# PSUM bank reassignment for the first pass, two pair banks in every pass, and a reordered Vector turn

A Trainium2 kernel in raw Bass, reviewed for correctness before it was run.

## The reference

~~~python
import numpy as np
import jax
import jax.numpy as jnp
def _softmax(x, axis=-1):
    return jax.nn.softmax(x, axis=axis)
def _gelu(x):
    return jax.nn.gelu(x, approximate=True)
def _silu(x):
    return jax.nn.silu(x)
def _sigmoid(x):
    return jax.nn.sigmoid(x)
def _layernorm(x, axis=-1, eps=1e-05):
    m = jnp.mean(x, axis=axis, keepdims=True)
    v = jnp.var(x, axis=axis, keepdims=True)
    return (x - m) / jnp.sqrt(v + eps)
def _scatter_add(tgt, idx, src, axis=0):
    return tgt.at[idx].add(src)
def _segment_sum(src, seg, n):
    return jax.ops.segment_sum(src, seg, n)
kernel_name = 'mk_gnn_resnorm_d2_gnn_r8_7d9b43'
def setup_inputs(seed: int=0):
    np.random.seed(seed)
    _w = jnp.asarray
    def _rec_inputs():
        import jax
        import jax.numpy as jnp
        _gk = jax.random.key(seed)
        x = 0.0001712 + 1 * jax.random.normal(jax.random.fold_in(_gk, 1), (12500, 16), jnp.float32)
        src = jax.random.randint(jax.random.fold_in(_gk, 2), (400000,), 0, 12500, jnp.int32)
        dst = jax.random.randint(jax.random.fold_in(_gk, 3), (400000,), 0, 12500, jnp.int32)
        _o = jnp.argsort(dst, stable=True)
        src = src[_o]
        dst = dst[_o]
        return (x, src, dst)
    x, src, dst = _rec_inputs()
    def _L0_gnn_setup():
        import jax, jax.numpy as jnp
        import numpy as np
        STALK_DIM = 16
        N_NODES = 6250
        N_EDGES = 50000
        HIDDEN = 64
        key = jax.random.key(seed)
        k1, k2, k3, k4 = jax.random.split(key, 4)
        d = STALK_DIM
        x = jax.random.normal(k1, (N_NODES, d), dtype=jnp.float32)
        edge_index = jax.random.randint(k2, (2, N_EDGES), 0, N_NODES, dtype=jnp.int64)
        W1 = jax.random.normal(k3, (HIDDEN, 2 * d), dtype=jnp.float32) * (1.0 / np.sqrt(2 * d))
        b1 = jnp.zeros((HIDDEN,), dtype=jnp.float32)
        W2 = jax.random.normal(k4, (d, HIDDEN), dtype=jnp.float32) * (1.0 / np.sqrt(HIDDEN))
        b2 = jnp.zeros((d,), dtype=jnp.float32)
        return {'x': x, 'edge_index': edge_index, 'W1': W1, 'b1': b1, 'W2': W2, 'b2': b2}
    _L0_gnn_all = _L0_gnn_setup()
    _L0_gnn_in = {k: v for k, v in _L0_gnn_all.items() if k in ('W1', 'b1', 'W2', 'b2')}
    del _L0_gnn_all
    def _L1_gnn_setup():
        import jax, jax.numpy as jnp
        import numpy as np
        key = jax.random.key(seed)
        k1, k2, k3, k4 = jax.random.split(key, 4)
        N, E, D = (12500, 400000, 16)
        x = jax.random.normal(k1, (N, D), dtype=jnp.float32)
        edge_index = jax.random.randint(k2, (2, E), 0, N, dtype=jnp.int64)
        s = 1.0 / np.sqrt(D)
        W1 = jax.random.normal(k3, (D, 16), dtype=jnp.float32) * s
        b1 = jnp.zeros((16,), dtype=jnp.float32)
        W2 = jax.random.normal(k4, (16, 16), dtype=jnp.float32) * s
        b2 = jnp.zeros((16,), dtype=jnp.float32)
        return {'x': x, 'edge_index': edge_index, 'W1': W1, 'b1': b1, 'W2': W2, 'b2': b2}
    _L1_gnn_all = _L1_gnn_setup()
    _L1_gnn_in = {k: v for k, v in _L1_gnn_all.items() if k in ('W1', 'b1', 'W2', 'b2')}
    del _L1_gnn_all
    return {'x': x, 'src': src, 'dst': dst, 'L0_gnn_W1': _L0_gnn_in['W1'], 'L0_gnn_b1': _L0_gnn_in['b1'], 'L0_gnn_W2': _L0_gnn_in['W2'], 'L0_gnn_b2': _L0_gnn_in['b2'], 'L1_gnn_W1': _L1_gnn_in['W1'], 'L1_gnn_b1': _L1_gnn_in['b1'], 'L1_gnn_W2': _L1_gnn_in['W2'], 'L1_gnn_b2': _L1_gnn_in['b2']}
def reference(x, src, dst, L0_gnn_W1, L0_gnn_b1, L0_gnn_W2, L0_gnn_b2, L1_gnn_W1, L1_gnn_b1, L1_gnn_W2, L1_gnn_b2):
    import jax
    import jax.numpy as jnp
    def _L0_gnn_ref(x, edge_index, W1, b1, W2, b2):
        import jax, jax.numpy as jnp
        import numpy as np
        STALK_DIM = 16
        N_NODES = 6250
        N_EDGES = 50000
        HIDDEN = 64
        d = x.shape[1]
        n = x.shape[0]
        src, dst = (edge_index[0], edge_index[1])
        xs, xd = (x[src], x[dst])
        def reflection(a, b):
            h = jax.nn.relu(jnp.concatenate([a, b], axis=1) @ W1.T + b1)
            return h @ W2.T + b2
        def householder(v):
            vn = v / jnp.maximum(jnp.linalg.norm(v, axis=1, keepdims=True), 1e-12)
            return jnp.eye(d, dtype=v.dtype)[None] - 2.0 * vn[:, :, None] * vn[:, None, :]
        F_s = householder(reflection(xs, xd))
        F_d = householder(reflection(xd, xs))
        L_sd = -jnp.einsum('eki,ekj->eij', F_s, F_d)
        ones_e = jnp.ones(src.shape[0], dtype=x.dtype)
        deg = jnp.zeros(n, dtype=x.dtype).at[src].add(ones_e).at[dst].add(ones_e)
        deg_inv_sqrt = 1.0 / jnp.sqrt(jnp.maximum(deg, 1e-05))
        coef = deg_inv_sqrt[src] * deg_inv_sqrt[dst]
        msg_s = coef[:, None] * jnp.einsum('eij,ej->ei', L_sd, xd)
        msg_d = coef[:, None] * jnp.einsum('eji,ej->ei', L_sd, xs)
        out = x - jnp.zeros_like(x).at[src].add(msg_s) - jnp.zeros_like(x).at[dst].add(msg_d)
        return jax.nn.relu(out)
    def _L1_gnn_ref(x, edge_index, W1, b1, W2, b2):
        import jax, jax.numpy as jnp
        import numpy as np
        N = x.shape[0]
        loop = jnp.arange(N, dtype=edge_index.dtype)
        row = jnp.concatenate([edge_index[0], loop])
        col = jnp.concatenate([edge_index[1], loop])
        deg = jax.ops.segment_sum(jnp.ones_like(col, dtype=x.dtype), col, num_segments=N)
        dinv = jnp.where(deg > 0, jax.lax.rsqrt(deg), 0.0)
        norm = dinv[row] * dinv[col]
        def gcn_conv(h, W, b):
            hw = h @ W
            msg = hw[row] * norm[:, None]
            agg = jax.ops.segment_sum(msg, col, num_segments=N)
            return agg + b
        h = jnp.tanh(gcn_conv(x, W1, b1))
        h = jnp.tanh(gcn_conv(h, W2, b2))
        return h
    edge_index = jnp.stack([src, dst])
    x = _layernorm(x + _L0_gnn_ref(x, edge_index, L0_gnn_W1, L0_gnn_b1, L0_gnn_W2, L0_gnn_b2), axis=-1)
    x = _layernorm(x + _L1_gnn_ref(x, edge_index, L1_gnn_W1, L1_gnn_b1, L1_gnn_W2, L1_gnn_b2), axis=-1)
    return x
_drawn_inputs = setup_inputs
def setup_inputs(seed=0):
    import zlib
    import numpy as np
    out = dict(_drawn_inputs(seed))
    spreads = {'L0_gnn_b1': (0.0, 0.8),
     'L0_gnn_b2': (0.0, 0.53),
     'L1_gnn_b1': (0.0, 0.1),
     'L1_gnn_b2': (0.0, 0.1)}
    factors = {}
    for name, (base, spread) in spreads.items():
        noise = np.random.default_rng([zlib.crc32(name.encode()), seed]).standard_normal(out[name].shape)
        drawn = base * np.exp(spread * noise) if base else spread * noise
        out[name] = jnp.asarray(drawn.astype(out[name].dtype))
    for name, factor in factors.items():
        out[name] = (out[name] * factor).astype(out[name].dtype)
    return out
~~~

## The kernel before

This version passed the check below.

Parts that the change does not touch are left out, as marked.

~~~python
import numpy as np
import concourse.bass as bass
import concourse.mybir as mybir
from contextlib import ExitStack
def ceil_div(a, b):
    return -(-a // b)
def gnn_kernel(nc, x, src, dst, mlp_w1, mlp_b1, mlp_w2, mlp_b2, gcn_w1, gcn_b1, gcn_w2, gcn_b2, out):
    F32, I32, BF16, F16 = mybir.dt.float32, mybir.dt.int32, mybir.dt.bfloat16, mybir.dt.float16
    ALU, ACT, AX = mybir.AluOpType, mybir.ActivationFunctionType, mybir.AxisListType
    P = 128
    N, D = x.shape
    E = src.shape[0]
    HID = mlp_w1.shape[0]
    EP = E // P
    T = 25
    GROUPS = EP // T
    SLOTS = 4
    STEP = T * SLOTS
    ITERS = GROUPS // SLOTS
    TP = 8
    TD = T - TP
    QUAD, QUADS, PAIRS = 4, TP // 4, TP // 2
    CHUNK = EP // 25
    assert EP * P == E and GROUPS * T == EP and ITERS * SLOTS + 1 == GROUPS
    assert 2 * HID == P and 2 * D == 32 and EP % 25 == 0
    BANKS = (1, 2, 2)
    BATCH = 5
    BATCHES = T // BATCH
    BANK = 512
    SUBS = ceil_div(T, BANK // P)
    PARTS = [range(j * T // SUBS, (j + 1) * T // SUBS) for j in range(SUBS)]
    assert all(len(c) * P <= BANK for c in PARTS)
    NB = ceil_div(N, P)
    PER = P // D
    NG = ceil_div(NB, PER)
    NBP = NG * PER
    NPAD = NB * P
    TAIL = N - (NB - 1) * P
    KT = PER
    NQ = NBP // KT
    R = D + 1
    COPIES = BATCH
    SKIP = 1 << 14
    FAR = 1 << 20
    assert SKIP >= NPAD and FAR >= E
    LN_EPS, DEG_MIN, NORM_MIN = 1e-5, 1e-5, 1e-24
    ctx = ExitStack()
    with ctx:
        ctx.enter_context(nc.allow_non_contiguous_dma(reason="small transposed weights"))
        def sb(name, shape, dt=F32):
            return ctx.enter_context(nc.sbuf_tensor(name, shape, dt))
        def sem(name):
            return ctx.enter_context(nc.semaphore(name))
        def sems(name):
            return [sem(f"{name}{k}") for k in range(SLOTS)]
        def dram(name, shape):
            return nc.dram_tensor(name, shape, F32, kind="Internal").ap()
# ... lines 58 to 72 left out
        HOT_WORDS = QUADS * KT * QUAD * P // 2
        early = sb("early", [P, HOT_WORDS])
        hot = early[:, :].bitcast(BF16).rearrange("p (q c e) -> p q c e", q=QUADS, c=KT)
        zeros = early[:, 0:CHUNK * R]
        iota_lo = early[:, CHUNK * R + 1:CHUNK * R + 1 + P * T // 2].bitcast(BF16).rearrange("p (j t) -> p j t", t=T)
# ... lines 78 to 98 left out
        WORDS = 2 * EP + T * P + T * NB + 64
# ... lines 100 to 112 left out
        for _ in range(5):
            pairs.append(shared[:, at:at + T * 2 * D].rearrange("p (t s c) -> p t s c", t=T, s=2))
            at += T * 2 * D
        refl, xw, prod, mirrored, msgs = pairs
        dots = shared[:, at:at + 2 * T].rearrange("p (t s) -> p t s", s=2)
        scale2 = shared[:, at + 2 * T:at + 4 * T].rearrange("p (t s) -> p t s", s=2)
        late = shared[:, at + 4 * T:at + 5 * T]
        at += 5 * T
        PW = (0, R, R + D, R + 2 * D)
# ... lines 122 to 137 left out
        put_i = sb("put_i", [P, SLOTS, T], I32)
        xsd = sb("xsd", [P, SLOTS, T, 2 * R])
        first_tab = sb("first_tab", [P, R])
        xd_in = sb("xd_in", [P, SLOTS, T, R])
        rows = xd_in[:, :, :, :].rearrange("p k t c -> p (k t c)")[:, 0:SLOTS * T * D].rearrange(
            "p (k t c) -> p k t c", k=SLOTS, t=T)
        xt = sb("xt", [2 * D, BANK])
        hid = sb("hid", [P, BANK])
        node_x = sb("node_x", [P, NBP, D])
        node_tab = sb("node_tab", [P, NBP, R + 1])
# ... lines 148 to 156 left out
        end_i = sb("end_i", [P, NB], I32)
        has_in = sb("has_in", [P, NB])
        dinv = sb("dinv", [P, NB])
        dis = sb("dis", [P, NB])
        st = [sb(f"st{i}", [P, NB]) for i in range(4)]
        last_hi = sb("last_hi", [P, NB])
        last_lo = sb("last_lo", [P, P])
        last_row = sb("last_row", [P, D])
        ps = ctx.enter_context(nc.psum_tensor("ps", [P, 8 * BANK], F32))
        ps_xt = ps[0:2 * D, 0:BANK]
        ps_eq = ps[:, BANK:2 * BANK].rearrange("p (t e) -> p t e", e=P)
        ps_h = ps[:, 2 * BANK:3 * BANK]
        ps_mg = ps[:, 3 * BANK:3 * BANK + T * R].rearrange("p (t c) -> p t c", c=R)
        ps_v = ps[:, 4 * BANK:4 * BANK + T * 2 * D].rearrange("p (t c) -> p t c", c=2 * D)
        ps_low = ps[:, 6 * BANK:7 * BANK]
        ps_pair = [ps[:, 7 * BANK:8 * BANK], ps[:, 0:BANK]]
        assert T * R <= BANK and T * 2 * D <= 2 * BANK and 2 * NQ * R <= BANK and QUAD * P == BANK
        ps_cnt = [ps[:, e * BANK:e * BANK + NB] for e in range(2)]
        ps_pre, ps_tot = ps[:, 2 * BANK:2 * BANK + NB], ps[:, 3 * BANK:3 * BANK + NB]
        ps_span = ps[:, 0:NB * D]
        ps_nt = ps[:, 0:NG * P]
        ps_nh = ps[:, 4 * BANK:4 * BANK + NG * P]
        edges_cleared, edges_loaded = sem("edges_cleared"), sem("edges_loaded")
        weights_cleared, weights_loaded = sem("weights_cleared"), sem("weights_loaded")
        node_cleared, node_loaded = sem("node_cleared"), sem("node_loaded")
        zeros_ready, dram_cleared = sem("zeros_ready"), sem("dram_cleared")
        consts_ready, pool_made = sem("consts_ready"), sem("pool_made")
        hot_ready, hot_free, counted = sem("hot_ready"), sem("hot_free"), sem("counted")
        prefix_in, prefix_out = sem("prefix_in"), sem("prefix_out")
        sqrt_in, sqrt_out = sem("sqrt_in"), sem("sqrt_out")
# ... lines 187 to 201 left out
        low_ready = [sem(f"low_ready{l}") for l in range(3)]
        low_copied = [sem(f"low_copied{l}") for l in range(3)]
        slot_hot = [sem(f"slot_hot{l}") for l in range(3)]
        pair_ready = [sem(f"pair_ready{l}") for l in range(3)]
        pair_free = [sem(f"pair_free{l}") for l in range(3)]
        picked = [sem(f"picked{l}") for l in range(3)]
        merge_ready, merged_ready = sem("merge_ready"), sem("merged_ready")
        scattered = sems("scattered")
        acc_loaded = sem("acc_loaded")
# ... lines 211 to 222 left out
        def _(sp):
            sp.wait_ge(edges_cleared, 1)
            sp.dma_start(src_i[:, 0:EP], src_v).then_inc(edges_loaded, 16)
            sp.dma_start(dst_i, dst_v).then_inc(edges_loaded, 16)
            sp.dma_start(prev_last[1:P, :], dst_v[0:P - 1, EP - 1:EP]).then_inc(edges_loaded, 16)
            sp.dma_start(next_first[0:P - 1, :], dst_v[1:P, 0:1]).then_inc(edges_loaded, 16)
            sp.wait_ge(node_cleared, 1)
            sp.dma_start(node_x[:, 0:NB - 1, :], x[0:(NB - 1) * P, :].rearrange(by_lo, l=P)).then_inc(node_loaded, 16)
            sp.dma_start(node_x[0:TAIL, NB - 1, :], x[(NB - 1) * P:N, :]).then_inc(node_loaded, 16)
            sp.wait_ge(table_ready[0], 1)
            sp.dma_start(table0.rearrange(by_lo, l=P), node_tab[:, 0:NB, 0:R]).then_inc(table_stored[0], 16)
            sp.wait_ge(starts_put, 16 * NB)
            for k in range(SLOTS):
                sp.dma_start(xd_in[:, k], xd_v[:, k * T:(k + 1) * T, :]).then_inc(xd_loaded[k], 16)
                sp.sem_inc(sums_stored[0][k], 16)
            def load_rows(i, k):
                sp.wait_ge(xd_spread, i * SLOTS + (k + 1))
                sp.dma_start(xd_in[:, k], xd_v[:, bass.ds(i * STEP + (STEP + k * T), T), :]).then_inc(xd_loaded[k], 16)
            def store_sums(l, i, k):
                sp.wait_ge(sums_ready[l], i * SLOTS + (k + 1))
                sp.dma_start(runsum_v[l][:, bass.ds(i * STEP + k * T, T), :], sums[:, k]).then_inc(sums_stored[l][k], 16)
            with sp.Fori(0, ITERS - 1) as i:
                for k in range(SLOTS):
                    load_rows(i, k)
                    store_sums(0, i, k)
            load_rows(ITERS - 1, 0)
            for k in range(SLOTS):
                store_sums(0, ITERS - 1, k)
            store_sums(0, ITERS, 0)
            sp.wait_ge(merged_ready, GROUPS)
            for b in range(SLOTS):
                sp.wait_ge(scattered[b], 16 * T * (ITERS + (b == 0)))
            for c in range(COPIES):
                sp.dma_start(acc_in[c], src_sums[c].rearrange(by_lo, l=P)).then_inc(acc_loaded, 16)
            for l in (1, 2):
                sp.wait_ge(table_ready[l], 1)
                sp.dma_start(tables[l - 1].rearrange(by_lo, l=P), node_t[:, 0:NB, :]).then_inc(table_stored[l], 16)
                for k in range(SLOTS):
                    sp.sem_inc(sums_stored[l][k], 16)
                with sp.Fori(0, ITERS) as i:
                    for k in range(SLOTS):
                        store_sums(l, i, k)
                store_sums(l, ITERS, 0)
            sp.wait_ge(out_ready, 1)
            sp.dma_start(out[0:(NB - 1) * P, :].rearrange(by_lo, l=P), agg[:, 0:NB - 1, :]).then_inc(out_stored, 16)
            sp.dma_start(out[(NB - 1) * P:N, :], agg[0:TAIL, NB - 1, :]).then_inc(out_stored, 16)
            sp.wait_ge(out_stored, 32)
        @block.gpsimd
        def _(pool):
# ... lines 272 to 285 left out
            pool.affine_select(out=before[:, :], in_=before[:, :], compare_op=ALU.is_gt, fill=0.0,
                               base=0, pattern=[[1, P]], channel_multiplier=-1).then_inc(consts_ready, 1)
            def hold(semaphore, value):
                pool.wait_ge(semaphore, value)
                pool.sem_inc(pool_turn, 1)
            def gather(into, table, index):
                return pool.indirect_dma_start(out=into, out_offset=None, in_=table,
# ... lines 293 to 299 left out
                ).then_inc(starts_put, 16)
            gather(first_tab[:, :], table0, first_i[:, :]).then_inc(first_row, 16)
            def gather_sources(k, j):
                for t in range(j * TD // BATCHES, (j + 1) * TD // BATCHES):
                    gather(xsd[:, k, t, 0:R], table0, idx[:, k, t:t + 1]).then_inc(gathered[0][k], 16)
            def scatter_messages(k, j):
                for t in range(j * BATCH, (j + 1) * BATCH):
                    pool.indirect_dma_start(
                        out=src_sums[t % COPIES], out_offset=bass.IndirectOffsetOnAxis(put_i[:, k, t:t + 1], 0),
                        in_=merged[:, k, t, :], in_offset=None, bounds_check=NPAD - 1, oob_is_err=False,
                        compute_op=ALU.add).then_inc(scattered[k], 16)
            LAG = SLOTS - 1
            def scatter_batch(i, b, j):
                if j == 0:
                    hold(merged_ready, i * SLOTS + (b + 1))
                    if b > 0:
                        hold(scattered[b - 1], i * (16 * T) + 16 * T)
                    elif not isinstance(i, int) or i > 0:
                        hold(scattered[SLOTS - 1], i * (16 * T))
                else:
                    hold(scattered[b], i * (16 * T) + 16 * BATCH * j)
                scatter_messages(b, j)
            for k in range(LAG):
                pool.wait_ge(idx_ready[0], k + 1)
                for j in range(BATCHES):
                    gather_sources(k, j)
            def gather_and_scatter(i, k, b_i, b):
                hold(idx_ready[0], i * SLOTS + (k + 1))
                for j in range(BATCHES):
                    gather_sources(k, j)
# ... lines 330 to 345 left out
            for l in (1, 2):
                pool.wait_ge(table_stored[l], 16)
                def gather_rows(i, k):
                    hold(idx_ready[l], i * SLOTS + (k + 1))
                    for t in range(TD):
                        gather(rows[:, k, t, :], tables[l - 1], idx[:, k, t:t + 1]).then_inc(gathered[l][k], 16)
# ... lines 352 to 357 left out
        def _(act):
# ... lines 359 to 386 left out
            def copy_low(l, n):
                act.wait_ge(low_ready[l], n)
                act.activation(low_row[:, :], ps_low, ACT.Copy).then_inc(low_copied[l], 1)
            def turn(g, second, first):
                for j, cols in enumerate(PARTS):
# ... lines 392 to 394 left out
                    if j == 1 and second:
                        copy_low(0, g * QUADS + 2 * QUADS)
                    if j == SUBS - 1 and first:
                        copy_low(0, g * QUADS + (2 * QUADS + 1))
                    act.wait_ge(h_ready, g * SUBS + (j + 1))
                    act.activation(hid[:, 0:w], ps_h[:, 0:w], ACT.Relu, bias=b1c[:, :]).then_inc(h_done, 1)
            for n in range(QUADS + 1):
                copy_low(0, n + 1)
            with act.Fori(0, GROUPS - 2) as g:
                turn(g, True, True)
            turn(GROUPS - 2, True, False)
            turn(GROUPS - 1, False, False)
            root(3)
            for l in (1, 2):
                act.wait_ge(nt_ready, l)
                for c in range(0, NG * P, BANK):
                    e = min(c + BANK, NG * P)
                    last = act.activation(node_xt[:, c:e], ps_nt[:, c:e], ACT.Copy)
                last.then_inc(nt_copied, 1)
                with act.Fori(0, GROUPS * QUADS + 1) as n:
                    copy_low(l, n + 1)
                act.wait_ge(tanh_in, l)
# ... lines 417 to 419 left out
        def _(pe):
            pe.wait_ge(zeros_ready, 1)
            for e in range(2):
                nc.tensor.matmul(ps_cnt[e], zeros[:, 0:P], zeros[:, 0:NB], start=True, stop=False)
            with pe.Fori(0, GROUPS) as i:
                for e in range(2):
                    pe.wait_ge(hot_ready, i * 2 + (e + 1))
# ... lines 427 to 437 left out
            def spread_low(l, k, q):
                for u in range(QUAD):
                    t = TD + q * QUAD + u
                    last = nc.tensor.matmul(ps_low[:, u * P:(u + 1) * P], low_s[:, k, t:t + 1].to_broadcast([P, P]),
                                            ident_h[:, :], start=True, stop=True)
                last.then_inc(low_ready[l], 1)
            def gather_column(l, w, u, bank):
                q, c0, at = u // QUAD, u % QUAD * P, u % 2 * NQ * w
                for c in range(KT):
                    for part in range(3):
                        last = nc.tensor.matmul(ps_pair[bank][:, at:at + NQ * w], hot[:, q, c, c0:c0 + P],
                                                parts[:, c, part, 0:NQ * w],
                                                start=c == part == 0, stop=c == KT - 1 and part == 2)
                if u % 2:
                    last.then_inc(pair_ready[l], 1)
            def count(i, k, per, more):
                return i * (SLOTS * per) + (k * per + more)
            def merge(i, k):
                pe.wait_ge(msgs_ready, count(i, k, 1, 1))
                for t in range(T):
                    for part in range(3):
                        w = R if part == 0 else D
                        last = nc.tensor.matmul(ps_mg[:, t, 0:w], same[:, k % 2, t, :], msg_parts[:, t, PW[part]:PW[part] + w],
                                                start=part == 0, stop=part == 2)
                last.then_inc(merge_ready, 1)
            def turn(i, k, merges=True, nexts=2):
                s = k % SLOTS
                columns = {0: (0,), 1: (1,), 2: (2,), 3: (3,), 4: (4, 5), 5: (6,), 6: (7,)}
                pe.wait_ge(gathered[0][s], (i + k // SLOTS) * (16 * TD) + 16 * TD)
                pe.wait_ge(picked[0], count(i, k, PAIRS, PAIRS))
                pe.wait_ge(xd_spread, count(i, k, 1, 1))
                def reflections(j):
                    pe.wait_ge(h_done, count(i, k, SUBS, j + 1))
                    if j == 0:
                        pe.wait_ge(v_free, count(i, k, 1, 1))
                    for u, t in enumerate(PARTS[j]):
                        last = nc.tensor.matmul(ps_v[:, t, :], hid[:, u * P:(u + 1) * P], w2c[:, :], start=True, stop=True)
                    if j == SUBS - 1:
                        last.then_inc(v_ready, 1)
                for j, cols in enumerate(PARTS):
                    for u, t in enumerate(cols):
                        last = nc.tensor.transpose(ps_xt[:, u * P:(u + 1) * P], xsd[:, s, t, 1:1 + 2 * D], ident[:, :])
                    last.then_inc(xt_ready, 1)
                    if nexts > 0:
                        for u in columns[j]:
                            if u % QUAD == 0:
                                pe.wait_ge(slot_hot[0], count(i, k, QUADS, QUADS + u // QUAD + 1))
                            if u % 2 == 0:
                                pe.wait_ge(pair_free[0], count(i, k, PAIRS, PAIRS + u // 2 + 1))
                            gather_column(0, R, u, 0)
                        if j == 1:
                            spread_low(0, (k + 1) % SLOTS, 1)
                    if j == SUBS - 1 and nexts > 1:
                        pe.wait_ge(idx_ready[0], count(i, k, 1, 3))
                        spread_low(0, (k + 2) % SLOTS, 0)
                    if j > 0:
                        reflections(j - 1)
                        pe.wait_ge(same_ready, count(i, k, SUBS, j))
                    for u, t in enumerate(cols):
                        for add, of in enumerate((low_s, high_s)):
                            last = nc.tensor.matmul(ps_eq[:, u, :], of[:, s, t:t + 1].to_broadcast([P, P]), ident_h[:, :],
                                                    start=add == 0, stop=add == 1)
                    last.then_inc(row_ready, 1)
                    pe.wait_ge(xt_copied, count(i, k, SUBS, j + 1))
                    w = len(cols) * P
                    nc.tensor.matmul(ps_h[:, 0:w], w1c[:, :], xt[:, 0:w], start=True, stop=True).then_inc(h_ready, 1)
                reflections(SUBS - 1)
                pe.wait_ge(same_ready, count(i, k, SUBS, SUBS))
                if merges:
                    merge(i, k - 1)
            pe.wait_ge(parts_ready[0], 1)
            pe.wait_ge(idx_ready[0], SLOTS)
            spread_low(0, 0, 0)
            for u in range(TP):
                if u % QUAD == 0:
                    pe.wait_ge(slot_hot[0], u // QUAD + 1)
                    if u == 0:
                        spread_low(0, 0, 1)
                    else:
                        spread_low(0, 1, 0)
                if u % 2 == 0:
                    pe.wait_ge(pair_free[0], u // 2 + 1)
                gather_column(0, R, u, 0)
            turn(0, 0, merges=False)
            with pe.Fori(0, ITERS - 1) as i:
                for k in range(1, SLOTS + 1):
                    turn(i, k)
            for g in range((ITERS - 1) * SLOTS + 1, GROUPS):
                turn(ITERS - 1, g - (ITERS - 1) * SLOTS, nexts=GROUPS - 1 - g)
            merge(ITERS, 0)
            def spans(l):
                pe.wait_ge(span_in[l], 1)
                flat = tmp[:, :, :].rearrange("p h c -> p (h c)")
                for c in range(0, NB * D, BANK):
                    e = min(c + BANK, NB * D)
                    last = nc.tensor.matmul(ps_span[:, c:e], last_lo[:, :], flat[:, c:e], start=True, stop=True)
                last.then_inc(span_out[l], 1)
            spans(0)
            for l in (1, 2):
# ... lines 537 to 543 left out
                    last = nc.tensor.matmul(ps_nh[:, b * P:(b + 1) * P], node_xt[:, b * P:(b + 1) * P], gcn_w[l - 1][:, :],
                                            start=True, stop=True)
                last.then_inc(nh_ready, 1)
                def gather_group(i, k):
                    for q in range(QUADS):
                        pe.wait_ge(slot_hot[l], count(i, k, QUADS, q + 1))
                        if q == QUADS - 1:
                            pe.wait_ge(idx_ready[l], count(i, k, 1, 2))
                            spread_low(l, (k + 1) % SLOTS, 0)
                        else:
                            spread_low(l, k, q + 1)
                        for u in range(q * QUAD, (q + 1) * QUAD):
                            if u % 2 == 0:
                                pe.wait_ge(pair_free[l], count(i, k, PAIRS, u // 2 + 1))
                            gather_column(l, D, u, u // 2 % 2)
                pe.wait_ge(parts_ready[l], 1)
                pe.wait_ge(idx_ready[l], SLOTS)
                spread_low(l, 0, 0)
                with pe.Fori(0, ITERS) as i:
                    for k in range(SLOTS):
                        gather_group(i, k)
                gather_group(ITERS, 0)
                spans(l)
        @block.vector
        def _(dve):
            v = nc.vector
            done = [0]
            base = [0]
            def step(ins):
                done[0] += 1
                ins.then_inc(dve_done, 1)
                dve.wait_ge(dve_done, base[0] + done[0])
            v.memset(prev_last[:, :], -1)
            v.memset(src_i[:, EP:], 0)
            v.memset(keep[:, EP:], 0.0)
            v.memset(low_h[:, EP:], 0.0)
            v.memset(high_h[:, EP:], 0.0)
# ... lines 581 to 613 left out
            for e in range(2):
                one_hots(e, 0)
            with dve.Fori(1, GROUPS) as i:
                for e in range(2):
                    dve.wait_ge(hot_free, i * 2 + (e - 1))
# ... lines 619 to 640 left out
            step(v.tensor_tensor_scan(total[:, :], ones[:, 0:NB], st[0][:, :], 0.0, ALU.mult, ALU.add))
            step(v.tensor_tensor(total[:, :], total[:, :], st[0][:, :], ALU.subtract))
            step(v.tensor_tensor(start[:, :], ps_pre, total[:, :], ALU.add))
            step(v.tensor_tensor(st[0][:, :], start[:, :], cnt[:, 1, :], ALU.add))
# ... lines 645 to 653 left out
            step(v.tensor_copy(low_h[:, 0:EP], split_i))
            step(v.tensor_tensor(high_h[:, 0:EP], src_i[:, 0:EP], split_i, ALU.subtract))
            def split_table(l, table, w):
                rest = wide_tmp[:, 0:NBP * w].rearrange("p (h c) -> p h c", c=w)
                by = "p (b k) c -> p k b c"
                left = table
                for part in range(3):
                    piece = parts[:, :, part, 0:NQ * w].rearrange("p k (b c) -> p k b c", c=w)
                    if part < 2:
                        step(v.tensor_copy(piece, left.rearrange(by, k=KT)))
                        step(v.tensor_tensor(rest.rearrange(by, k=KT), left.rearrange(by, k=KT), piece, ALU.subtract))
                        left = rest
                    else:
                        v.tensor_copy(piece, left.rearrange(by, k=KT)).then_inc(parts_ready[l], 1)
                dve.wait_ge(parts_ready[l], 1)
            def stage(l, k, col):
# ... lines 670 to 676 left out
                v.tensor_copy(idx[:, k, :], src_i[:, bass.ds(col, T)]).then_inc(idx_ready[l], 1)
            def count(i, k, per, more):
                return i * (SLOTS * per) + (k * per + more)
            def hot_rows(l, i, k, q):
                dve.wait_ge(low_copied[l], count(i, k, QUADS, q + 1))
                for c in range(KT):
                    last = v.tensor_scalar(hot[:, q, c, :], low_row[:, :], slot_id[:, c:c + 1], None, ALU.is_equal)
                last.then_inc(slot_hot[l], 1)
            def pick(l, w, i, k, pair, bank, to):
                s = k % SLOTS
                prods = picked_sb[:, 0:2 * NQ * w].rearrange("p (t b c) -> p t b c", t=2, c=w)
                dve.wait_ge(pair_ready[l], count(i, k, PAIRS, pair + 1))
                v.tensor_tensor(prods, ps_pair[bank][:, 0:2 * NQ * w].rearrange("p (t b c) -> p t b c", t=2, c=w),
                                high_hot[:, s, 2 * pair:2 * pair + 2, :].unsqueeze(3).to_broadcast([P, 2, NQ, w]),
                                ALU.mult).then_inc(pair_free[l], 1)
                dve.wait_ge(pair_free[l], count(i, k, PAIRS, pair + 1 + BANKS[l]))
                v.tensor_reduce(to, prods.rearrange("p t b c -> p t c b"), AX.X, ALU.add).then_inc(picked[l], 1)
                dve.wait_ge(picked[l], count(i, k, PAIRS, pair + 1))
            def running_sums(l, i, k, values):
                s = k % SLOTS
                dve.wait_ge(sums_stored[l][s], (i + k // SLOTS) * 16 + 16)
                for c in range(D):
                    last = v.tensor_tensor_scan(sums[:, s, :, c], keep_s[:, s, :], values(c),
                                                sums[:, (s - 1) % SLOTS, T - 1, c:c + 1], ALU.mult, ALU.add)
                last.then_inc(sums_ready[l], 1)
                dve.wait_ge(sums_ready[l], count(i, k, 1, 1))
            def start_pass(l):
                step(v.memset(sums[:, SLOTS - 1, T - 1, :], 0.0))
                for k in range(SLOTS):
                    stage(l, k, k * T)
                dve.wait_ge(idx_ready[l], SLOTS)
                dve.sem_inc(pair_free[l], BANKS[l])
            split_table(0, node_tab[:, :, 0:R], R)
            step(v.tensor_copy(msg_parts[:, :, D], pow2.to_broadcast([P, T])))
            dve.sem_inc(v_free, 1)
            start_pass(0)
            dve.wait_ge(weights_loaded, 16 * (11 + 2 * PER))
            dve.wait_ge(first_row, 16)
            v.tensor_copy(xsd[:, SLOTS - 1, T - 1, R:R + D], first_tab[:, 1:R])
            step(v.tensor_copy(xsd[:, SLOTS - 1, T - 1, R + D:2 * R], first_tab[:, 0:1]))
            def spread_rows(i, k):
                s = k % SLOTS
                dve.wait_ge(xd_loaded[s], (i + k // SLOTS) * 16 + 16)
                for c in range(R):
                    last = v.tensor_tensor_scan(xsd[:, s, :, R + c], keep_s[:, s, :], xd_in[:, s, :, c],
                                                xsd[:, (s - 1) % SLOTS, T - 1, R + c:R + c + 1], ALU.mult, ALU.add)
                last.then_inc(xd_spread, 1)
                dve.wait_ge(xd_spread, count(i, k, 1, 1))
            def equal_sources(i, k, j):
                s, part = k % SLOTS, PARTS[j]
                cols, w = slice(part.start, part.stop), len(part)
                dve.wait_ge(row_ready, count(i, k, SUBS, j + 1))
                v.tensor_tensor(same[:, k % 2, cols, :], ps_eq[:, 0:w, :],
                                src_f[:, s, cols].unsqueeze(2).to_broadcast([P, w, P]), ALU.is_equal).then_inc(same_ready, 1)
            def pick_rows(i, k, pair):
                t = TD + 2 * pair
                pick(0, R, i, k, pair, 0, xsd[:, k % SLOTS, t:t + 2, 0:R])
            def turn(i, k, nexts=3):
                g1 = count(i, k, 1, 1)
                wide = [P, T, 2, D]
                def equal(j):
                    if nexts > 0:
                        equal_sources(i, k + 1, j)
                def hot(q):
                    if nexts > 1:
                        hot_rows(0, i, k + 2, q)
                def pick(pair):
                    if nexts > 1:
                        pick_rows(i, k + 2, pair)
                dve.wait_ge(v_ready, g1)
                v.tensor_tensor(refl.rearrange("p t s c -> p t (s c)"), ps_v,
                                b2c[:, :].unsqueeze(1).to_broadcast([P, T, 2 * D]), ALU.add).then_inc(v_free, 1)
                dve.wait_ge(v_free, count(i, k, 1, 2))
                step(v.tensor_tensor(prod, refl, refl, ALU.mult))
                equal(0)
                step(v.tensor_reduce(scale2, prod, AX.X, ALU.add))
                step(v.tensor_scalar(scale2, scale2, NORM_MIN, 0.5, ALU.max, ALU.mult))
                equal(1)
                step(v.reciprocal(scale2, scale2))
                step(v.tensor_tensor(xw, xsd[:, k % SLOTS, :, 1:1 + 2 * D].rearrange("p t (s c) -> p t s c", s=2),
                                     xsd[:, k % SLOTS, :, 0:2 * R:2 * R - 1].unsqueeze(3).to_broadcast(wide), ALU.mult))
                pick(0)
                equal(2)
                hot(1)
                step(v.tensor_tensor(prod, refl, xw, ALU.mult))
                step(v.tensor_reduce(dots, prod, AX.X, ALU.add))
                step(v.tensor_tensor(dots, dots, scale2, ALU.mult))
                step(v.tensor_tensor(prod, refl, dots.unsqueeze(3).to_broadcast(wide), ALU.mult))
                equal(3)
                pick(1)
                step(v.tensor_tensor(mirrored, xw, prod, ALU.subtract))
                for s in range(2):
                    last = v.tensor_tensor(prod[:, :, s, :], refl[:, :, s, :], mirrored[:, :, 1 - s, :], ALU.mult)
                step(last)
                equal(4)
                step(v.tensor_reduce(dots, prod, AX.X, ALU.add))
                step(v.tensor_tensor(dots, dots, scale2, ALU.mult))
                step(v.tensor_tensor(prod, refl, dots.unsqueeze(3).to_broadcast(wide), ALU.mult))
                pick(2)
                equal(5)
                for s in range(2):
                    last = v.tensor_tensor(msgs[:, :, s, :], mirrored[:, :, 1 - s, :], prod[:, :, s, :], ALU.subtract)
                step(last)
                left = msgs[:, :, 0, :]
                for part in range(3):
                    piece = msg_parts[:, :, PW[part]:PW[part] + D]
                    if part < 2:
                        step(v.tensor_copy(piece, left))
                        step(v.tensor_tensor(prod[:, :, 0, :], left, piece, ALU.subtract))
                        left = prod[:, :, 0, :]
                    else:
                        v.tensor_copy(piece, left).then_inc(msgs_ready, 1)
                running_sums(0, i, k, lambda c: msgs[:, :, 1, c])
                equal(6)
                pick(3)
                if nexts > 1:
                    spread_rows(i, k + 2)
                if nexts > 2:
                    hot_rows(0, i, k + 3, 0)
                dve.wait_ge(merge_ready, g1)
                step(v.tensor_scalar(late, ps_mg[:, :, D], lead_max[:, :], float(SKIP), ALU.is_gt, ALU.mult))
                step(v.tensor_tensor(put_i[:, k % SLOTS, :], late, src_f[:, k % SLOTS, :], ALU.add))
                v.tensor_copy(merged[:, k % SLOTS, :, :], ps_mg[:, :, 0:D]).then_inc(merged_ready, 1)
                stage(0, k % SLOTS, i * STEP + (STEP + k * T))
            spread_rows(0, 0)
            spread_rows(0, 1)
            for q in range(QUADS):
                hot_rows(0, 0, 0, q)
                pick_rows(0, 0, 2 * q)
                pick_rows(0, 0, 2 * q + 1)
            hot_rows(0, 0, 1, 0)
# ... lines 808 to 814 left out
            LINKS = 22
# ... lines 816 to 821 left out
            base[0], done[0] = 0, before_loop + (ITERS - 1) * LINKS * SLOTS
            for g in range((ITERS - 1) * SLOTS, GROUPS):
                turn(ITERS - 1, g - (ITERS - 1) * SLOTS, nexts=GROUPS - 1 - g)
            def node_sums(l):
                step(v.tensor_scalar(last_row[:, :], sums[:, (GROUPS - 1) % SLOTS, T - 1, :], runs_on[:, :], None, ALU.mult))
                v.tensor_tensor(tmp[:, :, :], last_hi[:, :].unsqueeze(2).to_broadcast([P, NB, D]),
                                last_row[:, :].unsqueeze(1).to_broadcast([P, NB, D]), ALU.mult).then_inc(span_in[l], 1)
# ... lines 829 to 834 left out
            def layernorm(n, to, a):
                step(v.tensor_reduce(st[0][:, :], a, AX.X, ALU.add))
                step(v.tensor_scalar(st[0][:, :], st[0][:, :], 1.0 / D, None, ALU.mult))
                step(v.tensor_tensor(a, a, per_node(st[0]), ALU.subtract))
                step(v.tensor_tensor(tmp[:, :, :], a, a, ALU.mult))
                step(v.tensor_reduce(st[0][:, :], tmp[:, :, :], AX.X, ALU.add))
# ... lines 841 to 854 left out
            for l in (1, 2):
# ... lines 856 to 864 left out
                def turn(i, k):
                    to = rows[:, k, TD:, :]
                    pick(l, D, i, k, 0, 0, to[:, 0:2, :])
                    hot_rows(l, i, k, 1)
                    pick(l, D, i, k, 1, 1, to[:, 2:4, :])
                    pick(l, D, i, k, 2, 0, to[:, 4:6, :])
                    hot_rows(l, i, k + 1, 0)
                    pick(l, D, i, k, 3, 1, to[:, 6:8, :])
                    dve.wait_ge(gathered[l][k], i * (16 * TD) + 16 * TD)
                    running_sums(l, i, k, lambda c: rows[:, k, :, c])
# ... lines 875 to 894 left out
_INS = ['x', 'src', 'dst', 'L0_gnn_W1', 'L0_gnn_b1', 'L0_gnn_W2', 'L0_gnn_b2',
        'L1_gnn_W1', 'L1_gnn_b1', 'L1_gnn_W2', 'L1_gnn_b2']
def kernel(**inputs):
# ... lines 898 to 903 left out
    for name in _INS:
        a = _np.ascontiguousarray(inputs[name])
        arrays[f"in_{name}_dram"] = a
        args.append(nc.dram_tensor(f"in_{name}_dram", a.shape, _mybir.dt.from_np(a.dtype), kind="ExternalInput").ap())
    args.append(nc.dram_tensor("out_0_dram", inputs["x"].shape, _mybir.dt.float32, kind="ExternalOutput").ap())
# ... lines 909 to 912 left out
~~~

## The change

The first pass had only one PSUM bank for the gathered column pairs, so TensorE had to wait for VectorE after every pair. The change moves `ps_low` into the bank of `ps_mg`, which frees a bank, so that all three passes alternate between two pair banks. New waits on `merged_ready` and `low_copied` keep the two users of the shared bank apart, and `merged_ready` starts at one to suit the count. In the Vector turn, `spread_rows`, the `pick` calls and the `equal` calls are reordered so that TensorE's needs are met sooner.

~~~diff
--- before.py
+++ after.py
@@ -22,9 +22,9 @@
     QUAD, QUADS, PAIRS = 4, TP // 4, TP // 2
     CHUNK = EP // 25
     assert EP * P == E and GROUPS * T == EP and ITERS * SLOTS + 1 == GROUPS
     assert 2 * HID == P and 2 * D == 32 and EP % 25 == 0
-    BANKS = (1, 2, 2)
+    BANKS = 2
     BATCH = 5
     BATCHES = T // BATCH
     BANK = 512
     SUBS = ceil_div(T, BANK // P)
@@ -167,10 +167,10 @@
         ps_eq = ps[:, BANK:2 * BANK].rearrange("p (t e) -> p t e", e=P)
         ps_h = ps[:, 2 * BANK:3 * BANK]
         ps_mg = ps[:, 3 * BANK:3 * BANK + T * R].rearrange("p (t c) -> p t c", c=R)
         ps_v = ps[:, 4 * BANK:4 * BANK + T * 2 * D].rearrange("p (t c) -> p t c", c=2 * D)
-        ps_low = ps[:, 6 * BANK:7 * BANK]
-        ps_pair = [ps[:, 7 * BANK:8 * BANK], ps[:, 0:BANK]]
+        ps_low = ps[:, 3 * BANK:4 * BANK]
+        ps_pair = [ps[:, (6 + b) * BANK:(7 + b) * BANK] for b in range(BANKS)]
         assert T * R <= BANK and T * 2 * D <= 2 * BANK and 2 * NQ * R <= BANK and QUAD * P == BANK
         ps_cnt = [ps[:, e * BANK:e * BANK + NB] for e in range(2)]
         ps_pre, ps_tot = ps[:, 2 * BANK:2 * BANK + NB], ps[:, 3 * BANK:3 * BANK + NB]
         ps_span = ps[:, 0:NB * D]
@@ -248,9 +248,9 @@
             load_rows(ITERS - 1, 0)
             for k in range(SLOTS):
                 store_sums(0, ITERS - 1, k)
             store_sums(0, ITERS, 0)
-            sp.wait_ge(merged_ready, GROUPS)
+            sp.wait_ge(merged_ready, GROUPS + 1)
             for b in range(SLOTS):
                 sp.wait_ge(scattered[b], 16 * T * (ITERS + (b == 0)))
             for c in range(COPIES):
                 sp.dma_start(acc_in[c], src_sums[c].rearrange(by_lo, l=P)).then_inc(acc_loaded, 16)
@@ -310,9 +310,9 @@
                         compute_op=ALU.add).then_inc(scattered[k], 16)
             LAG = SLOTS - 1
             def scatter_batch(i, b, j):
                 if j == 0:
-                    hold(merged_ready, i * SLOTS + (b + 1))
+                    hold(merged_ready, i * SLOTS + (b + 2))
                     if b > 0:
                         hold(scattered[b - 1], i * (16 * T) + 16 * T)
                     elif not isinstance(i, int) or i > 0:
                         hold(scattered[SLOTS - 1], i * (16 * T))
@@ -483,10 +483,12 @@
                             if u % QUAD == 0:
                                 pe.wait_ge(slot_hot[0], count(i, k, QUADS, QUADS + u // QUAD + 1))
                             if u % 2 == 0:
                                 pe.wait_ge(pair_free[0], count(i, k, PAIRS, PAIRS + u // 2 + 1))
-                            gather_column(0, R, u, 0)
+                            gather_column(0, R, u, u // 2 % BANKS)
                         if j == 1:
+                            if merges:
+                                pe.wait_ge(merged_ready, count(i, k, 1, 0))
                             spread_low(0, (k + 1) % SLOTS, 1)
                     if j == SUBS - 1 and nexts > 1:
                         pe.wait_ge(idx_ready[0], count(i, k, 1, 3))
                         spread_low(0, (k + 2) % SLOTS, 0)
@@ -503,8 +505,12 @@
                     nc.tensor.matmul(ps_h[:, 0:w], w1c[:, :], xt[:, 0:w], start=True, stop=True).then_inc(h_ready, 1)
                 reflections(SUBS - 1)
                 pe.wait_ge(same_ready, count(i, k, SUBS, SUBS))
                 if merges:
+                    if nexts > 1:
+                        pe.wait_ge(low_copied[0], count(i, k, QUADS, 2 * QUADS + 1))
+                    else:
+                        pe.wait_ge(low_copied[0], GROUPS * QUADS)
                     merge(i, k - 1)
             pe.wait_ge(parts_ready[0], 1)
             pe.wait_ge(idx_ready[0], SLOTS)
             spread_low(0, 0, 0)
@@ -516,9 +522,9 @@
                     else:
                         spread_low(0, 1, 0)
                 if u % 2 == 0:
                     pe.wait_ge(pair_free[0], u // 2 + 1)
-                gather_column(0, R, u, 0)
+                gather_column(0, R, u, u // 2 % BANKS)
             turn(0, 0, merges=False)
             with pe.Fori(0, ITERS - 1) as i:
                 for k in range(1, SLOTS + 1):
                     turn(i, k)
@@ -554,16 +560,17 @@
                             spread_low(l, k, q + 1)
                         for u in range(q * QUAD, (q + 1) * QUAD):
                             if u % 2 == 0:
                                 pe.wait_ge(pair_free[l], count(i, k, PAIRS, u // 2 + 1))
-                            gather_column(l, D, u, u // 2 % 2)
+                            gather_column(l, D, u, u // 2 % BANKS)
                 pe.wait_ge(parts_ready[l], 1)
                 pe.wait_ge(idx_ready[l], SLOTS)
                 spread_low(l, 0, 0)
                 with pe.Fori(0, ITERS) as i:
                     for k in range(SLOTS):
                         gather_group(i, k)
                 gather_group(ITERS, 0)
+                pe.wait_ge(low_copied[l], GROUPS * QUADS + 1)
                 spans(l)
         @block.vector
         def _(dve):
             v = nc.vector
@@ -688,9 +695,9 @@
                 dve.wait_ge(pair_ready[l], count(i, k, PAIRS, pair + 1))
                 v.tensor_tensor(prods, ps_pair[bank][:, 0:2 * NQ * w].rearrange("p (t b c) -> p t b c", t=2, c=w),
                                 high_hot[:, s, 2 * pair:2 * pair + 2, :].unsqueeze(3).to_broadcast([P, 2, NQ, w]),
                                 ALU.mult).then_inc(pair_free[l], 1)
-                dve.wait_ge(pair_free[l], count(i, k, PAIRS, pair + 1 + BANKS[l]))
+                dve.wait_ge(pair_free[l], count(i, k, PAIRS, pair + 1 + BANKS))
                 v.tensor_reduce(to, prods.rearrange("p t b c -> p t c b"), AX.X, ALU.add).then_inc(picked[l], 1)
                 dve.wait_ge(picked[l], count(i, k, PAIRS, pair + 1))
             def running_sums(l, i, k, values):
                 s = k % SLOTS
@@ -704,12 +711,13 @@
                 step(v.memset(sums[:, SLOTS - 1, T - 1, :], 0.0))
                 for k in range(SLOTS):
                     stage(l, k, k * T)
                 dve.wait_ge(idx_ready[l], SLOTS)
-                dve.sem_inc(pair_free[l], BANKS[l])
+                dve.sem_inc(pair_free[l], BANKS)
             split_table(0, node_tab[:, :, 0:R], R)
             step(v.tensor_copy(msg_parts[:, :, D], pow2.to_broadcast([P, T])))
             dve.sem_inc(v_free, 1)
+            dve.sem_inc(merged_ready, 1)
             start_pass(0)
             dve.wait_ge(weights_loaded, 16 * (11 + 2 * PER))
             dve.wait_ge(first_row, 16)
             v.tensor_copy(xsd[:, SLOTS - 1, T - 1, R:R + D], first_tab[:, 1:R])
@@ -729,9 +737,9 @@
                 v.tensor_tensor(same[:, k % 2, cols, :], ps_eq[:, 0:w, :],
                                 src_f[:, s, cols].unsqueeze(2).to_broadcast([P, w, P]), ALU.is_equal).then_inc(same_ready, 1)
             def pick_rows(i, k, pair):
                 t = TD + 2 * pair
-                pick(0, R, i, k, pair, 0, xsd[:, k % SLOTS, t:t + 2, 0:R])
+                pick(0, R, i, k, pair, pair % BANKS, xsd[:, k % SLOTS, t:t + 2, 0:R])
             def turn(i, k, nexts=3):
                 g1 = count(i, k, 1, 1)
                 wide = [P, T, 2, D]
                 def equal(j):
@@ -748,32 +756,33 @@
                                 b2c[:, :].unsqueeze(1).to_broadcast([P, T, 2 * D]), ALU.add).then_inc(v_free, 1)
                 dve.wait_ge(v_free, count(i, k, 1, 2))
                 step(v.tensor_tensor(prod, refl, refl, ALU.mult))
                 equal(0)
+                if nexts > 1:
+                    spread_rows(i, k + 2)
                 step(v.tensor_reduce(scale2, prod, AX.X, ALU.add))
                 step(v.tensor_scalar(scale2, scale2, NORM_MIN, 0.5, ALU.max, ALU.mult))
                 equal(1)
                 step(v.reciprocal(scale2, scale2))
                 step(v.tensor_tensor(xw, xsd[:, k % SLOTS, :, 1:1 + 2 * D].rearrange("p t (s c) -> p t s c", s=2),
                                      xsd[:, k % SLOTS, :, 0:2 * R:2 * R - 1].unsqueeze(3).to_broadcast(wide), ALU.mult))
+                equal(2)
                 pick(0)
-                equal(2)
                 hot(1)
                 step(v.tensor_tensor(prod, refl, xw, ALU.mult))
                 step(v.tensor_reduce(dots, prod, AX.X, ALU.add))
                 step(v.tensor_tensor(dots, dots, scale2, ALU.mult))
                 step(v.tensor_tensor(prod, refl, dots.unsqueeze(3).to_broadcast(wide), ALU.mult))
                 equal(3)
+                step(v.tensor_tensor(mirrored, xw, prod, ALU.subtract))
                 pick(1)
-                step(v.tensor_tensor(mirrored, xw, prod, ALU.subtract))
                 for s in range(2):
                     last = v.tensor_tensor(prod[:, :, s, :], refl[:, :, s, :], mirrored[:, :, 1 - s, :], ALU.mult)
                 step(last)
                 equal(4)
                 step(v.tensor_reduce(dots, prod, AX.X, ALU.add))
                 step(v.tensor_tensor(dots, dots, scale2, ALU.mult))
                 step(v.tensor_tensor(prod, refl, dots.unsqueeze(3).to_broadcast(wide), ALU.mult))
-                pick(2)
                 equal(5)
                 for s in range(2):
                     last = v.tensor_tensor(msgs[:, :, s, :], mirrored[:, :, 1 - s, :], prod[:, :, s, :], ALU.subtract)
                 step(last)
@@ -785,13 +794,12 @@
                         step(v.tensor_tensor(prod[:, :, 0, :], left, piece, ALU.subtract))
                         left = prod[:, :, 0, :]
                     else:
                         v.tensor_copy(piece, left).then_inc(msgs_ready, 1)
+                pick(2)
                 running_sums(0, i, k, lambda c: msgs[:, :, 1, c])
                 equal(6)
                 pick(3)
-                if nexts > 1:
-                    spread_rows(i, k + 2)
                 if nexts > 2:
                     hot_rows(0, i, k + 3, 0)
                 dve.wait_ge(merge_ready, g1)
                 step(v.tensor_scalar(late, ps_mg[:, :, D], lead_max[:, :], float(SKIP), ALU.is_gt, ALU.mult))
~~~

## The check

The check is the build for the chip, then a run in the instruction-level simulator with its race detector on. The run must end, and the outputs must be finite and agree with the reference within bounds. The ways it can end:

A. it passes
B. a data race: two accesses to the same memory (SBUF, PSUM or DRAM) that nothing orders, a PSUM bank conflict among them
C. a semaphore race: a wait that different increments can meet, or an increment or clear that is not ordered with a wait and can change what the wait sees
D. deadlock or hang: instructions wait on each other for ever, whether the build finds the cycle, the simulator stops, or the run times out
E. NaN or inf turns up in an output or on the way
F. wrong values: finite, but they differ from the reference by more than the check allows
G. a read of memory that was never written or still holds another tile's data, or an access out of bounds
H. the build refuses the kernel: no space, an operand or instruction that the hardware rules do not allow, or a check of the builder such as low-precision accumulation
I. the chip stops the program with an error

## The review, before the run

Numbers used: GROUPS = 125, ITERS = 31, QUADS = 2, PAIRS = 4, SUBS = 7. Below, g is the group number 4i+k.

**Bank 3, now `ps_low` and `ps_mg`.** This place deserves the least trust. TensorE writes both, ScalarE reads `ps_low`, and VectorE reads `ps_mg`.

- Merge over an uncopied `ps_low`: PE turn g ends with `merge(i, k - 1)`. The last spread before it is group g+2, q=0, at j=6. Its copy brings `low_copied[0]` to 2(g+2)+1, which equals `count(i, k, QUADS, 2 * QUADS + 1)`.
- In the tail, turn 123 spreads only group 124, q=1, which is copy 250 = `GROUPS * QUADS`. Turn 124 spreads nothing. ScalarE makes 3 + 2·123 + 1 = 250 copies, so the wait is met.
- Spread over an unread `ps_mg`: the first spread after a merge is at j=1 of the next turn. In turn g the last merge was group g-2. With the initial `dve.sem_inc(merged_ready, 1)`, reading group m out brings the semaphore to m+2, so `count(i, k, 1, 0)` = g is exact. At g=1 no merge has happened and the initial one meets the wait.
- Both VectorE reads of `ps_mg` (`late` and `merged`) precede or carry that increment.
- Written-bits: merge and spread never interleave on TensorE, and each opens with `start=True`. Clearing the bank's bits therefore breaks no open sum.

**Other users of bank 3.**

- `ps_tot` is consumed by stepped VectorE work before `idx_ready[0]` reaches 4, which gates the first spread.
- `ps_span` needs 1568 columns and reaches into bank 3. Passes 1 and 2 make 1 + 125·2 = 251 spreads, and the new wait before `spans(l)` is 251. `spans(0)` follows the 250 wait and `span_in[0]`.
- `ps_nt` also reaches bank 3. ScalarE copies it out before the `ps_nh` matmuls, whose results lead to `parts_ready[l]`.

**Pair banks 6 and 7.** `pair_free` starts at 2, and pair n waits for n+1, so pair n-2 has been read. PAIRS is even, so `u // 2 % BANKS` and `pair % BANKS` keep alternating across groups. VectorE's own wait, `pair + 1 + BANKS`, matches its increment. `ps_nh` overlaps these banks, but VectorE reads it before `parts_ready[l]`.

**`merged_ready` consumers.** Pool waits for 4i+b+2 and SP for 126, both shifted by the initial one. PE uses the shifted count too. All increments come from VectorE in order.

**Deadlock.** PE turn g at j=1 needs the end of DVE turn g-2. From PE and ScalarE that turn needs nothing later than PE turn g-1, its merge, and the group g+1, q=0 copy from ScalarE turn g-1.

- At j=4, u=4 needs `pick(0)` and `hot(1)`. Both sit before `equal(3)` and need only PE work through j=2.
- At j=5, u=6 needs `pick(1)`, which sits before `equal(4)` and needs PE work through j=3.
- The late `pick(2)` follows `equal(5)`. PE first needs it for u=0 of its next turn.
- The `low_copied` wait before merge adds no cycle, since ScalarE makes that copy before its last relu of the turn.

**Earlier `spread_rows(i, k + 2)`.** It writes slot (g+2)%4, last transposed in PE turn g-2, while `v_ready` already covers turn g. The carry from group g+1 was spread in turn g-1. SP's load for group g+2 waits for the spread of group g-2 and behind `store_sums` of group g-3. Pool's gathers into that slot touch the disjoint columns 0:R.

**Reuse of `hot` and `low_row`.** VectorE overwrites a `hot` quad only after picking the last pair that used it. Each new spread follows the `slot_hot` wait for the previous quad, as before.

**Steps and numerics.** The number of `step` calls in a turn is unchanged, so `LINKS = 22` still holds. The arithmetic and accumulation order are the same.

**Residual doubt.** `pick(2)` now runs while `msgs[:, :, 1, :]` is still needed by `running_sums`. If `picked_sb` shared bytes with `msgs`, values would be wrong. Its declaration is not shown, but the visible carving advances `at` for each buffer, so overlap is unlikely. Omitted lines could also hold an old `merged_ready` count or a `BANKS[l]`; nothing shown suggests either.

Chances: A 0.86, B 0.05, C 0.02, D 0.03, E 0.005, F 0.02, G 0.005, H 0.01, I 0.00.

Forecast: A

## The result

The version passed the check.

## Which parts matter

Each of these was run through the same check:

- the change without its part at lines 314 to 507 (from `hold(merged_ready, i * SLOTS + (b + 1))`) of the kernel before: read memory that it had not written, or went out of bounds ("RuntimeError: Attempt to read data for sbuf tensor put_i (id: 46) accessed memory that's uninitialized")

## Why

The most delicate place is bank 3, now used by `ps_low` (written by TensorE, read by ScalarE) and `ps_mg` (written by TensorE, read by VectorE). Let g = 4i + k.

**A spread must not overwrite an unread `ps_mg`.** In PE turn g the first spread is `spread_low(0, (k + 1) % SLOTS, 1)` at j=1, and the last merge before it was group g-2. VectorE reads that group in `late` and in the copy that carries `.then_inc(merged_ready, 1)`. With the seed `dve.sem_inc(merged_ready, 1)`, the semaphore then stands at g, which is the value of `pe.wait_ge(merged_ready, count(i, k, 1, 0))`. Nothing earlier in that turn reaches as far. The `slot_hot` wait is met by `hot_rows(0, i, k + 3, 0)`, which VectorE runs before it reads `ps_mg`, and the `v_free` wait in `reflections(0)` comes after the spread. Without the new wait the two accesses would be unordered (not run).

**The seed is needed as well.** Turn 1 waits for 1 at j=1, and its merge of group 0 stands later in the same turn. Unseeded, PE at j=1 would wait for VectorE's readout of group 0, and that readout needs the merge PE has not reached (not run).

**The seed shifts every other waiter.** Pool's `hold` became `b + 2` and SP's wait became `GROUPS + 1`. The run with lines 314 to 507 put back decides this for Pool. Its `hold(merged_ready, i * SLOTS + (b + 1))` asks for 1 at i=0, b=0, and the seed alone meets that. The scatter then used `put_i` before VectorE had written it: "Attempt to read data for sbuf tensor put_i (id: 46) accessed memory that's uninitialized". In the version that passed, the value 2 arrives only after the stepped write of `put_i` and the copy into `merged`.

**A merge must not overwrite an uncopied `ps_low`.** The last spread of turn g is group g+2, q=0. ScalarE's copy of it brings `low_copied[0]` to 2g+5, the value of `count(i, k, QUADS, 2 * QUADS + 1)`. In turn 123 that formula would give 251, while ScalarE makes only 250 copies in the first pass. The branch on `nexts > 1` avoids that hang (not run). The wait may be stricter than strictly required: ScalarE issues the copy before the relu whose `h_done` PE already awaits in `reflections(SUBS - 1)`. No run isolates it.

**Written-bits.** The Trainium skill's page "PSUM — Partial Sum Buffer" says a matmul that starts a group clears the bits of the whole bank in its quadrants. Merge and spread run one after the other on TensorE, and each column group is closed before the next starts, so no open sum is lost.

**Pair banks.** With `BANKS` seeds on `pair_free`, pair n is written only after pair n-2 has been read. `u // 2 % BANKS` on PE and `pair % BANKS` on VectorE name the same bank for the same pair. Four pairs per group is even, so the banks keep alternating across group boundaries and pair n-2 is the pair that last used pair n's bank. An odd count per group would keep the parity local while the two-back credit crossed it.

**The reordered Vector turn.** PE at j=4 needs `pick(0)` and `hot(1)`, which stand before `equal(3)`. At j=5 it needs `pick(1)`, which stands before `equal(4)`. Neither sits behind an `equal` that needs the waiting PE step. The `step` calls only changed places, so `LINKS = 22` still matches.

**Not settled.** The run with the part left out restores the older Pool threshold and the older in-turn bank choice and drops both PE waits together, and it stops at the first of these. It says nothing of the PE waits or the bank choice alone. The wait before `spans(l)` and the moves in the Vector turn were not left out in any run.

## On a chip

The simulator pass does not show that ScalarE, VectorE and TensorE stay apart in bank 3 under real timing; the Trainium skill's page "PSUM — Partial Sum Buffer" says two engines in one bank and quadrant at once raise an error and can return wrong data, even for two reads. By the code, the semaphores keep them apart. Whether the second pair bank saves time is likewise open, and nothing shown measures it.

## The review in hindsight

The forecast was right. The deciding step was the count for bank 3: "reading group m out brings the semaphore to m+2, so `count(i, k, 1, 0)` = g is exact", together with "Pool waits for 4i+b+2 and SP for 126, both shifted by the initial one." The run with the older Pool threshold fails on `put_i`, which confirms that the shift carries weight.

One small flaw stands in the deadlock part. The review says of `pick(2)` that "PE first needs it for u=0 of its next turn". PE already needs it at the head of that turn, at `pe.wait_ge(picked[0], count(i, k, PAIRS, PAIRS))`, which asks for all four picks. The conclusion holds, because VectorE reaches `pick(2)` and `pick(3)` without needing anything from that later turn.

The doubt about `picked_sb` sharing bytes with `msgs` rested on a declaration in lines left out, and the passing run gave it no support.

## What to carry to other kernels

When a semaphore gets an initial increment so that a new waiter can start, list every older waiter on it and raise each threshold by the same amount; here the older Pool threshold let a scatter read indices that had not been written. When two tensors move into one PSUM bank, check both directions of reuse with numbers, the first and last trips included, since the bank's written-bits and collisions go by bank and quadrant and not by tensor.
